# A change to a kernel

A Trainium2 kernel in raw Bass. Each change is traced through the code before it is run; then its result is given, and at the end why.

## The inputs

From the reference program:

~~~python
kernel_name = 'mk_pixart_seq_d2_seqx_r4_45ae61'
~~~

The reference program's inputs, by name, type and shape:

~~~text
x: float32 [64, 128, 256]
ctx_768: float32 [64, 128, 192]
cond_1024: float32 [64, 256]
L0_xcond_ln1_w: float32 [256]
L0_xcond_ln1_b: float32 [256]
L0_xcond_ln2_w: float32 [256]
L0_xcond_ln2_b: float32 [256]
L0_xcond_ln3_w: float32 [256]
L0_xcond_ln3_b: float32 [256]
L0_xcond_Wqkv: float32 [256, 768]
L0_xcond_bqkv: float32 [768]
L0_xcond_Wos: float32 [256, 256]
L0_xcond_bos: float32 [256]
L0_xcond_Wq: float32 [256, 256]
L0_xcond_bq: float32 [256]
L0_xcond_Wk: float32 [192, 256]
L0_xcond_bk: float32 [256]
L0_xcond_Wv: float32 [192, 256]
L0_xcond_bv: float32 [256]
L0_xcond_Woc: float32 [256, 256]
L0_xcond_boc: float32 [256]
L0_xcond_W1: float32 [256, 1024]
L0_xcond_b1: float32 [1024]
L0_xcond_W2: float32 [1024, 256]
L0_xcond_b2: float32 [256]
L0_xcond_Wmod: float32 [256, 1536]
L0_xcond_bmod: float32 [1536]
L1_xcond_ln1_w: float32 [256]
L1_xcond_ln1_b: float32 [256]
L1_xcond_g1_w: float32 [256, 256]
L1_xcond_g1_b: float32 [256]
L1_xcond_b1_w: float32 [256, 256]
L1_xcond_b1_b: float32 [256]
L1_xcond_ln2_w: float32 [256]
L1_xcond_ln2_b: float32 [256]
L1_xcond_g2_w: float32 [256, 256]
L1_xcond_g2_b: float32 [256]
L1_xcond_b2_w: float32 [256, 256]
L1_xcond_b2_b: float32 [256]
L1_xcond_sa_wq: float32 [256, 1024]
L1_xcond_sa_wkv: float32 [256, 2048]
L1_xcond_sa_wo: float32 [1024, 256]
L1_xcond_sa_bo: float32 [256]
L1_xcond_ca_lnc_w: float32 [192]
L1_xcond_ca_lnc_b: float32 [192]
L1_xcond_ca_wq: float32 [256, 1024]
L1_xcond_ca_wkv: float32 [192, 2048]
L1_xcond_ca_wo: float32 [1024, 256]
L1_xcond_ca_bo: float32 [256]
L1_xcond_ff_w1: float32 [256, 1024]
L1_xcond_ff_b1: float32 [1024]
L1_xcond_ff_w2: float32 [1024, 256]
L1_xcond_ff_b2: float32 [256]
~~~

## The kernel

This version passes the check below. Parts that the changes do not touch are left out, as marked.

~~~python
import concourse.bass as bass
from concourse import mybir
from concourse.alu_op_type import AluOpType as ALU
from collections import defaultdict, namedtuple
from contextlib import ExitStack
F = mybir.dt.float32
R = mybir.dt.float32r
ACT = mybir.ActivationFunctionType
AX = mybir.AxisListType.X
NB, T, D, CD, CH = 64, 128, 256, 192, 96
G = 4
NG = NB // G
NX = 4
NSTG = 3
NH = 3
NP0, NPT0 = 5, 6
NP1, NPT1 = 4, 4
L0 = "L0_xcond_"
L1 = "L1_xcond_"
KIND = "aafbbf"
STEP = {"a": 16, "b": 16, "f": 8}
SET = (0, 1, 2, 3, 3, 4)
CROSS = (1, 4)
ATT = {0: 0, 1: 1, 3: 2, 4: 3}
FFN = {2: 0, 5: 1}
WFF = {2: ("W1", "W2", "b1"), 5: ("f1", "f2", "ff_b1")}
T0 = {0: 45}
END = {}
# ... lines 29 to 31 left out
FIRST, LAST = T0[0] - 45, END[5] + 20
Tile = namedtuple("Tile", "n p a g b u")
Half = namedtuple("Half", "i p g b h")
Part = namedtuple("Part", "p g c i")
Batch = namedtuple("Batch", "p g b")
PLANS = (
    (("Wqkv", 128, 2, 768), ("Wos", 128, 2, 256), ("Wq", 128, 2, 256), ("Wk", CH, 2, 256), ("Wv", CH, 2, 256),
     ("Woc", 128, 2, 256), ("W1", 128, 2, 1024), ("W2", 128, 8, 256)),
    (("sq", 128, 2, 1024), ("skv", 128, 2, 2048), ("so", 128, 8, 256)),
    (("cq", 128, 2, 1024), ("ckv", CH, 2, 2048), ("co", 128, 8, 256)),
    (("f1", 128, 2, 1024), ("f2", 128, 8, 256)),
)
W = {}
# ... lines 45 to 47 left out
        W[_key] = (_off, _rows, _c, _n)
        _off += _c * _n
SOURCE = {k: L0 + k for k in ("Wqkv", "Wos", "Wq", "Wk", "Wv", "Woc", "W1", "W2")}
SOURCE.update(sq=L1 + "sa_wq", skv=L1 + "sa_wkv", so=L1 + "sa_wo", cq=L1 + "ca_wq", ckv=L1 + "ca_wkv", co=L1 + "ca_wo",
              f1=L1 + "ff_w1", f2=L1 + "ff_w2")
ROWS = {}
# ... lines 54 to 60 left out
    def __init__(self, e):
        self.e, self.seen = e, {}
    def wait_ge(self, sem, value):
        if value > self.seen.get(sem.name, 0):
            self.seen[sem.name] = value
            self.e.wait_ge(sem, value)
class Banks:
    def __init__(self):
        self.at, self.back, self.turn = {}, {}, defaultdict(int)
    def add(self, use, banks, sem, value):
        bank = banks[self.turn[banks] % len(banks)]
        self.turn[banks] += 1
        self.at[use] = bank, self.back.get(bank, (sem, 0))
        self.back[bank] = (sem, value)
    def bank(self, use):
        return self.at[use][0]
    def free(self, use):
        return self.at[use][1]
class Ring:
    def __init__(self, size):
        self.size, self.at, self.back = size, {}, []
    def add(self, use, sem, value):
        self.at[use] = len(self.back)
        self.back.append((sem, value))
    def slot(self, use):
        return self.at[use] % self.size
    def free(self, use):
        k = self.at[use] - self.size
        return self.back[k] if k >= 0 else (self.back[0][0], 0)
def schedule():
    at = defaultdict(list)
    n = half = 0
    for p, kind in enumerate(KIND):
        for g in range(NG):
# ... lines 95 to 114 left out
            if p in CROSS:
# ... lines 116 to 119 left out
                        at["c_norm", tg - 11 + b // 2].append(Batch(p, g, b))
                    at["c_root", tg - 12].append((p, g))
                for c in range(2):
                    at["c_turn", tg - (13 if p == 1 else 6) + c].append(Part(p, g, c, 0))
                    at["c_hf", tg - (12 if p == 1 else 6) + c].append(Part(p, g, c, 0))
                    at["c_split", tg - (11 if p == 1 else 5) + c].append(Part(p, g, c, 0))
            for b in range(G):
                at["bias", tg + b * (2 if kind == "a" else 1)].append(Batch(p, g, b))
            if kind == "f":
# ... lines 129 to 170 left out
    chunks = [(T0[0] - 20, "Wqkv", 0), (T0[0] - 20, "Wqkv", 1)]
    for i, key in enumerate(("Wos", "Wq", "Wk", "Wv", "Woc")):
# ... lines 173 to 175 left out
    for i, (key, c) in enumerate((("sq", 0), ("sq", 1), ("skv", 0), ("skv", 1))):
# ... lines 177 to 181 left out
    for w, (tick, key, c) in enumerate(chunks):
# ... lines 183 to 186 left out
def build(nc, a, out):
    ctx = ExitStack()
    with ctx:
        def sb(name, shape, dt=F, stack=ctx):
            return stack.enter_context(nc.sbuf_tensor(name, shape, dt))
        def sem(name):
            return ctx.enter_context(nc.semaphore("s_" + name))
        STG = [sb(f"STG{i}", [128, 1024]) for i in range(NSTG)]
        WH = sb("WH", [128, 8192], R)
        WL = sb("WL", [128, 8192], R)
        X = [sb(f"X{i}", [128, G, D]) for i in range(NX)]
        Z = sb("Z", [128, G, D])
        HF = [sb(f"HF{i}", [128, 2, 512]) for i in range(2)]
        HH = [sb(f"HH{i}", [128, 2, 512], R) for i in range(NH)]
        HL = [sb(f"HL{i}", [128, 2, 512], R) for i in range(NH)]
        NM = [sb(f"NM{i}", [128, 8]) for i in range(2)]
        NM0 = [sb(f"NM0_{i}", [128, 8]) for i in range(3)]
        RL = [sb(f"RL{i}", [128, 4]) for i in range(NP0)]
        ST = [sb(f"ST{i}", [128, G, 6]) for i in range(2)]
        MV = [sb(f"MV{i}", [128, G, 2]) for i in range(2)]
        VE = [sb(f"VE{i}", [128, G]) for i in range(2)]
        RS = [sb(f"RS{i}", [128, G]) for i in range(2)]
        CST, CMV, CVE, CRS = (sb(k, s) for k, s in (("CST", [128, G, 6]), ("CMV", [128, G, 2]), ("CVE", [128, G]), ("CRS", [128, G])))
        MODS = sb("MODS", [128, 5, 2, NB])
        MODB = sb("MODB", [128, 5, 2, NB])
        ID = sb("ID", [128, 128])
        MASK = sb("MASK", [128, 2])
        ROPE = sb("ROPE", [128, 4, 64])
        COL = sb("COL", [128, 64])
        CCOL = sb("CCOL", [CH, 4])
        MH = sb("MH", [128, G])
        TB = sb("TB", [128, 4, D])
        V = [sb(f"V{i}", [128, 512]) for i in range(3)]
        before, soft, gated, spare, first, second = (ExitStack() for _ in range(6))
        with before:
            PRO = sb("PRO", [128, 8448], stack=before)
        with soft:
            PR = [sb(f"PR{i}", [128, 512], stack=soft) for i in range(NP0)]
            PT = [sb(f"PT{i}", [128, 512], stack=soft) for i in range(NPT0)]
        with gated:
            GF = [sb(f"GF{i}", [128, 512], stack=gated) for i in range(3)]
            GL = [sb(f"GL{i}", [128, 512], R, stack=gated) for i in range(4)]
            GH = [sb(f"GH{i}", [128, 512], R, stack=gated) for i in range(4)]
# ... lines 230 to 233 left out
        sb("SHARED", [128, 512 * (NP0 + NPT0)])
        OH = [sb(f"OH{i}", [128, 2, 128], R) for i in range(3)]
        OL = [sb(f"OL{i}", [128, 2, 128], R) for i in range(3)]
        CX = [sb(f"CX{i}", [128, G, CD]) for i in range(2)]
        with first:
            AH = [sb(f"AH{i}", [128, 2, 512], R, stack=first) for i in range(2)]
            AL = [sb(f"AL{i}", [128, 2, 512], R, stack=first) for i in range(2)]
            ONES = sb("ONES", [128, 512], R, stack=first)
            BK = sb("BK", [128, 2, 256], R, stack=first)
        with second:
            KT = [sb(f"KT{i}", [128, 512], stack=second) for i in range(2)]
            OH1 = [sb(f"OH1{i}", [128, 4, 128], R, stack=second) for i in range(2)]
            OL1 = [sb(f"OL1{i}", [128, 4, 128], R, stack=second) for i in range(2)]
            ZZ = [sb(f"ZZ{i}", [128, 2, 512], stack=second) for i in range(2)]
            QT = [sb(f"QT{i}", [128, 512], stack=second) for i in range(2)]
        KBH, KBL = ([w[:, 4096 + 2048 * i:6144 + 2048 * i].rearrange("p (c e n) -> p c e n", c=2, e=2) for i in range(2)] for w in (WH, WL))
        BANKS = ctx.enter_context(nc.psum_tensor("BANKS", [128, 8, 512], F))
        PS = [BANKS[:, i, :] for i in range(8)]
        SCR = nc.dram_tensor("x_scratch", [NB, T, D], F, kind="Internal").ap()
        ROWB = PRO[0:64, 7680:7808]
        CROWB = PRO[0:4, 7808:7808 + CH]
        BKF = PRO[0:1, 7936:8448].rearrange("p (i n) -> p i n", i=2)
        CND = PRO[0:NB, 5120:5376]
        SIG = PRO[0:NB, 5376:5632]
        SIL = PRO[0:NB, 5632:5888]
        SLT = PRO[:, 5888:6016].rearrange("p (c b) -> p c b", c=2)
        CNT = PRO[:, 6016:6144].rearrange("p (c b) -> p c b", c=2)
        MOD = PRO[:, 6144:6144 + 20 * NB].rearrange("p (m b) -> p m b", m=20)
        s_ident, s_mask, s_rope, s_rows, s_crows, s_cond, s_wmod, s_wgb, s_bkin = (
            sem(k) for k in ("ident", "mask", "rope_in", "rows", "crows", "cond", "wmod", "wgb", "bkin"))
# ... lines 264 to 266 left out
        s_cin = [sem(f"cin{i}") for i in range(2)]
        s_win = [sem(f"win{i}") for i in range(NSTG)]
        s_pro_t, s_col, s_silu, s_sil, s_slt, s_mod_mm, s_mod, s_mods, s_half, s_vzero, s_bkz, s_bk = (
            sem(k) for k in ("pro_t", "col", "silu", "sil", "slt", "mod_mm", "mod", "mods", "half", "vzero", "bkz", "bk"))
        s_whi, s_wlo = sem("whi"), sem("wlo")
        s_st, s_mv, s_ve, s_rs, s_z = (sem(k) for k in ("st", "mv", "ve", "rs", "z"))
        s_cst, s_cmv, s_cve, s_crs, s_cz = (sem(k) for k in ("cst", "cmv", "cve", "crs", "cz"))
        s_turn, s_hf, s_hh, s_hl = (sem(k) for k in ("turn", "hf", "hh", "hl"))
        s_bias, s_res = sem("bias"), sem("res")
        s_q, s_ah, s_al, s_k, s_kbh, s_kbl, s_v, s_vd = (sem(k) for k in ("q", "ah", "al", "k", "kbh", "kbl", "v", "vd"))
        s_s0, s_nm0, s_s, s_nm, s_exp, s_rl, s_nrm, s_t, s_pt_a, s_pt_d, s_pv0, s_pv = (
            sem(k) for k in ("s0", "nm0", "s", "nm", "exp", "rl", "nrm", "t", "pt_a", "pt_d", "pv0", "pv"))
        s_oh, s_ol, s_y = sem("oh"), sem("ol"), sem("y")
        s_qk, s_rc, s_rt, s_zz, s_qt, s_qt_c, s_kt, s_kt_c, s_v1, s_va = (
            sem(k) for k in ("qk", "rc", "rt", "zz", "qt", "qt_copied", "kt", "kt_copied", "v1", "va"))
        s_up, s_gf, s_gh, s_gl, s_dn = (sem(k) for k in ("up", "gf", "gh", "gl", "dn"))
        at, chunks = schedule()
        ticks = range(FIRST, LAST)
        NL0 = 2 * 16 * NG
        def xq(p, g):
            return NG * p + g
        def cq(p, g):
            return (NG if p == 4 else 0) + g
        def npr(t):
            k = t.n % NL0
            return (k % NP1, k - NP1) if t.n >= NL0 else (k % NP0, k - NP0)
        def npt(t):
            k = t.n % NL0
            return (k % NPT1, k - NPT1) if t.n >= NL0 else (k % NPT0, k - NPT0)
        def pt_done(t):
            if t.n >= NL0:
                return s_pt_a, NL0 // 4 + t.n - NL0 + 1
            return (s_pt_a, t.n // 4 + 1) if t.u == 3 else (s_pt_d, 3 * (t.n // 4) + t.u + 1)
        def o_use(x):
            return NL0 // 4 + x.i
        def ffj(p, g, j):
            return 8 * (NG * FFN[p] + g) + j
        w_ready = {}
        for w, (_, key, c) in enumerate(chunks):
            w_ready[key] = w + 1
            w_ready[key, c] = w + 1
# ... lines 308 to 311 left out
        for key in ("sq", "skv"):
# ... lines 313 to 322 left out
        def last_half(p, g):
            return 8 * (NG * (ATT[p] - 2) + g) + 7
        hid, hparts = Ring(NH), {}
        tp, pj = Banks(), Ring(2)
        TWO, FOUR = (4, 5), (4, 5, 6, 7)
        for tick in ticks:
# ... lines 329 to 337 left out
        for tick in ticks:
# ... lines 339 to 369 left out
        def h_of(p, g, context=False):
            return hid.at[context, p, g], hid.slot((context, p, g))
        def wview(buf, key):
            off, rows, c, n = W[key]
            return buf[0:rows, off:off + c * n].rearrange("p (c n) -> p c n", c=c)
        def col(name, j=0):
            return COL[:, ROWS[name] + j:ROWS[name] + j + 1]
        def wchunk(key, c):
            off, rows, cc, n = W[key]
            size = 768 if key == "Wqkv" else 1024
            return rows, size * c, min(size, cc * n - size * c), off + size * c
        block = ctx.enter_context(nc.Block())
        @block.sync
        def _(e):
# ... lines 384 to 388 left out
                v = src[key] if key in src else a[key]
                n = {"bqk": 4, "b1": 8, "ff_b1": 8, "bmod": 12}.get(key, 2)
                e.dma_start(ROWB[r:r + n, :], v.rearrange("(r c) -> r c", c=128)).then_inc(s_rows, 16)
            e.dma_start(CROWB[0:2, :], a[L1 + "ca_lnc_w"].rearrange("(r c) -> r c", c=CH)).then_inc(s_crows, 16)
            e.dma_start(CROWB[2:4, :], a[L1 + "ca_lnc_b"].rearrange("(r c) -> r c", c=CH)).then_inc(s_crows, 16)
            e.dma_start(CND, a["cond_1024"]).then_inc(s_cond, 16)
            e.dma_start(PRO[:, 0:3072].rearrange("p (c n) -> p c n", c=2),
                        a[L0 + "Wmod"].rearrange("(c p) n -> p c n", p=128)).then_inc(s_wmod, 16)
            def biases(p):
                names = {0: (L0 + "bos", None), 1: (L0 + "boc", L0 + "bv"), 2: (L0 + "b2",), 3: (L1 + "sa_bo",), 4: (L1 + "ca_bo",),
                         5: (L1 + "ff_b2",)}[p]
                for i, key in enumerate(names):
                    v = a[L0 + "bqkv"][512:768] if key is None else a[key]
                    if p > 1:
                        q.wait_ge(s_bias, 64 * (p - 1))
                    e.dma_start(TB[:, 2 * (p % 2) + i, :], v.partition_broadcast(128)).then_inc(s_tb[p], 16)
            for tick in ticks:
# ... lines 406 to 421 left out
                for w, key, c in at["w_load", tick]:
                    rows, lo, m, _ = wchunk(key, c)
                    off, _, cc, n = W[key]
                    q.wait_ge(s_wlo, w - NSTG + 1)
                    if n >= 768:
                        c0, k0 = divmod(lo, n)
                        src = a[SOURCE[key]].rearrange("(c p) n -> p c n", p=rows)[:, c0, k0:k0 + m]
                        e.dma_start(STG[w % NSTG][0:rows, 0:m], src).then_inc(s_win[w % NSTG], 16)
                    else:
                        c0, c1 = lo // n, (lo + m) // n
                        src = a[SOURCE[key]].rearrange("(c p) n -> p c n", p=rows)[:, c0:c1, :]
                        e.dma_start(STG[w % NSTG][0:rows, 0:m].rearrange("p (c n) -> p c n", n=n), src).then_inc(s_win[w % NSTG], 16)
                for p, g in at["load_c", tick]:
                    u = cq(p, g)
                    if u >= 2:
                        pp, gg = (4, g - 2) if p == 4 and g >= 2 else (1, (u - 2) % NG)
                        q.wait_ge(s_turn, hparts["c_turn", Part(pp, gg, 1, 0)] + 1)
                    e.dma_start(CX[u % 2][:, :, :], a["ctx_768"][G * g:G * g + G].rearrange("b t d -> t b d")).then_inc(s_cin[u % 2], 16)
                done = [(x.p, x.g) for x in at["res0", tick] if x.b == G - 1]
                done += [(x.p, x.g) for x in at["out", tick - 1] if x.b == G - 1 and x.h == 1]
                done += [(p, g) for p, g, j in at["down", tick - 1] if j == 7]
# ... lines 443 to 450 left out
        def _(e):
            q = Queue(e)
            def three(o, pieces, first=True, last=True):
                n = len(pieces)
                for i, (lh, ll, rh, rl) in enumerate(pieces):
                    e.matmul(o, lh, rh, start=first and i == 0, stop=False)
                    e.matmul(o, lh, rl, start=False, stop=False)
                    made = e.matmul(o, ll, rh, start=False, stop=last and i == n - 1)
                return made
            def project_t(key, col0, h, rows, bank, first=True):
                wh, wl = wview(WH, key), wview(WL, key)
                s = slice(col0, col0 + 128)
                return three(bank[:, :], [(wh[:, c, s], wl[:, c, s], HH[h][0:rows, c, :], HL[h][0:rows, c, :]) for c in range(2)], first)
            def project(key, col0, width, h, rows, b, bank):
                wh, wl = wview(WH, key), wview(WL, key)
                s, cols = slice(128 * b, 128 * b + 128), slice(col0, col0 + width)
                return three(bank[:, 0:width], [(HH[h][0:rows, c, s], HL[h][0:rows, c, s], wh[:, c, cols], wl[:, c, cols]) for c in range(2)])
            def modulation(sets, done):
                for s in sets:
                    for m in (range(4 * s, 4 * s + 4) if s < 3 else [12 + 2 * (s - 3) + i for i in (0, 1, 4, 5)]):
                        if m < 12:
                            ls = [PRO[:, 1536 * c + 128 * m:1536 * c + 128 * m + 128] for c in range(2)]
                            rhs = SLT
                            q.wait_ge(s_wmod, 16)
                        else:
                            k, j = divmod(m - 12, 2)
                            ls = [PRO[:, 3072 + 512 * k + 256 * c + 128 * j:3072 + 512 * k + 256 * c + 128 * j + 128] for c in range(2)]
                            rhs = CNT
                            q.wait_ge(s_wgb, 64)
                        bank = PS[done % 4]
                        q.wait_ge(s_mod, done - 3)
                        e.matmul(bank[:, 0:NB], ls[0], rhs[:, 0, :], start=True, stop=False)
                        e.matmul(bank[:, 0:NB], ls[1], rhs[:, 1, :], start=False, stop=True).then_inc(s_mod_mm, 1)
                        done += 1
            q.wait_ge(s_ident, 16)
            q.wait_ge(s_rows, 16 * len(ROWS))
            q.wait_ge(s_crows, 32)
            e.transpose(PS[4][:, 0:64], ROWB, ID[0:64, 0:64])
            e.transpose(PS[4][0:CH, 64:68], CROWB, ID[0:4, 0:4]).then_inc(s_pro_t, 1)
            q.wait_ge(s_sil, 1)
            for c in range(2):
                e.transpose(PS[5][:, 64 * c:64 * c + 64], SIL[:, 128 * c:128 * c + 128], ID[0:64, 0:64])
# ... lines 493 to 496 left out
            for tick in ticks:
# ... lines 498 to 513 left out
                for p, g, j in at["q", tick]:
                    u, h = h_of(p, g)
                    key = "Wq" if p == 1 else "Wqkv"
                    q.wait_ge(s_hl, 2 * u + 2)
                    q.wait_ge(s_wlo, w_ready[key])
                    q.wait_ge(*tp.free(("q", p, g, j)))
                    project_t(key, 128 * j, h, 128, PS[tp.bank(("q", p, g, j))]).then_inc(s_q, 1)
                for p, g, j in at["k", tick]:
                    u, h = h_of(p, g, p == 1)
                    key, col0 = ("Wk", 0) if p == 1 else ("Wqkv", 256)
                    q.wait_ge(s_hl, 2 * u + 2)
                    q.wait_ge(s_wlo, w_ready[key])
                    q.wait_ge(s_bk, 2)
                    q.wait_ge(*tp.free(("k", p, g, j)))
                    bank = PS[tp.bank(("k", p, g, j))]
                    e.matmul(bank[:, :], BK[:, p, 128 * j:128 * j + 128], ONES[:, :], start=True, stop=False)
                    project_t(key, col0 + 128 * j, h, W[key][1], bank, False).then_inc(s_k, 1)
                for x in at["v", tick]:
                    u, h = h_of(x.p, x.g, x.p == 1)
                    key = "Wv" if x.p == 1 else "Wqkv"
                    q.wait_ge(s_hl, 2 * u + 2)
                    q.wait_ge(s_wlo, w_ready[key])
                    q.wait_ge(*tp.free(("v", x)))
                    made = project(key, 0 if x.p == 1 else 512, D, h, W[key][1], x.b, PS[tp.bank(("v", x))])
                    made.then_inc(s_v, 1)
                for x in at["pv0", tick]:
                    vi = 4 * xq(x.p, x.g) + x.b
# ... lines 541 to 599 left out
                for x in at["c_turn", tick]:
                    bank = PS[tp.bank(("c_turn", x))]
                    u = cq(x.p, x.g)
                    q.wait_ge(s_cin[u % 2], 16 * (u // 2 + 1))
                    if x.p == 4:
                        q.wait_ge(s_cz, x.g + 1)
                    q.wait_ge(*tp.free(("c_turn", x)))
                    for b in range(G):
                        made = e.transpose(bank[0:CH, 128 * b:128 * b + 128], CX[u % 2][:, b, CH * x.c:CH * x.c + CH], ID[:, :])
                    made.then_inc(s_turn, 1)
                for x in at["scores", tick]:
                    q.wait_ge(s_exp, NL0 + 2 * x.i)
# ... lines 612 to 620 left out
                for x in at["v1", tick]:
                    u, h = h_of(x.p, x.g, x.p == 4)
                    key = "ckv" if x.p == 4 else "skv"
                    q.wait_ge(s_hl, 2 * u + 2)
                    q.wait_ge(s_wlo, w_ready[key])
                    q.wait_ge(*pj.free(("v1", x.i)))
                    made = project(key, 1024 + 512 * x.h, 512, h, W[key][1], x.b, PS[pj.slot(("v1", x.i))])
                    made.then_inc(s_v1, 1)
                for x in at["out", tick]:
                    key, c0, k = ("co" if x.p == 4 else "so"), 4 * x.h, x.i % 2
# ... lines 631 to 637 left out
                for x, i in at["qk", tick]:
                    u, h = h_of(x.p, x.g, x.p == 4 and i == 1)
                    key, col0 = (("ckv" if x.p == 4 else "skv"), 512 * x.h) if i else (("cq" if x.p == 4 else "sq"), 512 * x.h)
                    q.wait_ge(s_hl, 2 * u + 2)
                    q.wait_ge(s_wlo, w_ready[key, 2] if i else w_ready[key])
                    q.wait_ge(*pj.free(("qk", x.i, i)))
                    project(key, col0, 512, h, W[key][1], x.b, PS[pj.slot(("qk", x.i, i))]).then_inc(s_qk, 1)
                for p, g, j in at["up", tick]:
                    u, h = h_of(p, g)
                    q.wait_ge(s_hl, 2 * u + 2)
                    q.wait_ge(s_wlo, w_ready[WFF[p][0]])
                    q.wait_ge(s_exp, NL0 if p == 2 else 2 * NL0)
                    q.wait_ge(*pj.free(("up", p, g, j)))
                    project_t(WFF[p][0], 128 * j, h, 128, PS[pj.slot(("up", p, g, j))]).then_inc(s_up, 1)
                for p, g, j in at["down", tick]:
                    f = ffj(p, g, j)
                    wh, wl = wview(WH, WFF[p][1]), wview(WL, WFF[p][1])
# ... lines 655 to 668 left out
        def _(e):
# ... lines 670 to 672 left out
            for tick in ticks:
# ... lines 674 to 729 left out
                    e.activation(QT[x.i % 2][:, :], PS[tp.bank(("q_turn", x.i))][:, :], ACT.Copy).then_inc(s_qt_c, 1)
                for x in at["c_hf", tick]:
                    u, _ = h_of(x.p, x.g, True)
                    o, i = HF[u % 2][0:CH, x.c, :], PS[tp.bank(("c_turn", x))][0:CH, :]
                    q.wait_ge(s_turn, hparts["c_turn", x] + 1)
                    q.wait_ge(s_hl, 2 * u + x.c - 3)
                    if x.p == 4:
# ... lines 737 to 758 left out
                    e.activation(GF[f % 3][:, :], PS[pj.slot(("up", p, g, j))][:, :], ACT.Gelu, bias=col(WFF[p][2], j)).then_inc(s_gf, 1)
                for w, key, c in at["w_split", tick]:
                    rows, _, m, o = wchunk(key, c)
                    q.wait_ge(s_win[w % NSTG], 16 * (w // NSTG + 1))
                    if (key, c) in w_free:
                        q.wait_ge(*w_free[key, c])
                    e.activation(WH[0:rows, o:o + m], STG[w % NSTG][0:rows, 0:m], ACT.Copy).then_inc(s_whi, 1)
        @block.vector
        def _(e):
            q = Queue(e)
            def modulation(sets, done):
                for s in sets:
                    for m in (range(4 * s, 4 * s + 4) if s < 3 else [12 + 2 * (s - 3) + i for i in (0, 1, 4, 5)]):
                        if m < 12:
                            bias = col("bmod", m)
                        else:
                            k, j = divmod(m - 12, 2)
                            bias = col(L1 + ("g1_b", "g2_b", "b1_b", "b2_b")[k], j)
                        q.wait_ge(s_mod_mm, done + 1)
                        e.tensor_scalar(MOD[:, m, :], PS[done % 4][:, 0:NB], bias, None, ALU.add, ALU.bypass).then_inc(s_mod, 1)
                        done += 1
                    q.wait_ge(s_mod, done)
                    for c in range(2):
                        if s < 3:
                            shift, scale = MOD[:, 4 * s + c, :], MOD[:, 4 * s + 2 + c, :]
                            w, b = col(f"{L0}ln{s + 1}_w", c), col(f"{L0}ln{s + 1}_b", c)
                        else:
                            scale, shift = MOD[:, 12 + 2 * (s - 3) + c, :], MOD[:, 16 + 2 * (s - 3) + c, :]
                            w, b = col(f"{L1}ln{s - 2}_w", c), col(f"{L1}ln{s - 2}_b", c)
                        e.tensor_scalar(MODS[:, s, c, :], scale, 1.0, w, ALU.add, ALU.mult)
                        e.tensor_scalar(MODB[:, s, c, :], scale, 1.0, b, ALU.add, ALU.mult).then_inc(s_slt, 1)
                        q.wait_ge(s_slt, 2 + 2 * s + c)
                        made = e.tensor_tensor(MODB[:, s, c, :], MODB[:, s, c, :], shift, ALU.add)
                    made.then_inc(s_mods, 1)
# ... lines 793 to 798 left out
            e.tensor_tensor(SIL, CND, SIG, ALU.mult).then_inc(s_sil, 1)
            q.wait_ge(s_pro_t, 1)
            e.tensor_copy(COL[:, :], PS[4][:, 0:64])
            e.tensor_copy(CCOL[:, :], PS[4][0:CH, 64:68]).then_inc(s_col, 1)
            q.wait_ge(s_col, 1)
            q.wait_ge(s_pro_t, 2)
            e.tensor_copy(CNT, PS[5][:, 128:256].rearrange("p (c b) -> p c b", c=2))
            e.tensor_copy(SLT, PS[5][:, 0:128].rearrange("p (c b) -> p c b", c=2)).then_inc(s_slt, 1)
            modulation([0], 0)
            for tick in ticks:
# ... lines 809 to 834 left out
                        q.wait_ge(s_y, o_use(x) + 1)
                        q.wait_ge(s_bias, 4 * u + x.b + 1)
                        e.tensor_tensor(xb, PS[7][:, 0:D], xb, ALU.add).then_inc(s_res, 1)
                for x in at["v_out", tick]:
                    vi = 4 * xq(x.p, x.g) + x.b
                    bank = PS[tp.bank(("v", x))]
                    q.wait_ge(s_v, vi + 1)
# ... lines 842 to 910 left out
                    e.tensor_scalar(VE[u % 2][:, :], MV[u % 2][:, :, 1], 1e-5, None, ALU.add, ALU.bypass).then_inc(s_ve, 1)
                for x in at["c_stats", tick]:
                    u = cq(x.p, x.g)
                    q.wait_ge(s_cin[u % 2], 16 * (u // 2 + 1))
                    e.bn_stats(CST[:, x.b, :], CX[u % 2][:, x.b, :]).then_inc(s_cst, 1)
                    q.wait_ge(s_cst, 4 * x.g + x.b + 1)
                    e.bn_aggr(CMV[:, x.b, :], CST[:, x.b, :]).then_inc(s_cmv, 1)
                for x in at["c_norm", tick]:
# ... lines 919 to 927 left out
                for x in at["c_split", tick]:
                    u, k = h_of(x.p, x.g, True)
                    q.wait_ge(s_hf, hparts["c_turn", x] + 1)
                    q.wait_ge(*hid.free((True, x.p, x.g)))
                    e.tensor_copy(HH[k][0:CH, x.c, :], HF[u % 2][0:CH, x.c, :]).then_inc(s_hh, 1)
                for x, i in at["qk", tick]:
                    bank = PS[pj.slot(("qk", x.i, i))]
                    p3 = bank[:, :].rearrange("p (h d) -> p h d", h=8)
# ... lines 936 to 964 left out
        def _(e):
# ... lines 966 to 971 left out
            for tick in ticks:
# ... lines 973 to 980 left out
                for x in at["c_split", tick]:
                    u, k = h_of(x.p, x.g, True)
                    q.wait_ge(s_hh, 2 * u + x.c + 1)
                    e.tensor_tensor(HL[k][0:CH, x.c, :], HF[u % 2][0:CH, x.c, :], HH[k][0:CH, x.c, :].bitcast(F), ALU.subtract).then_inc(s_hl, 1)
                for x, i in at["qk", tick]:
                    z = ZZ[x.i % 2][:, i, :]
                    q.wait_ge(s_rt, 2 * x.i + i + 1)
# ... lines 988 to 1007 left out
_INS = ["x", "ctx_768", "cond_1024"] + [L0 + k for k in (
# ... lines 1009 to 1012 left out
def _constants():
    import numpy as np
    f = np.float32
    inv = (f(1.0) / np.power(f(10000.0), np.arange(0, 64, 2, dtype=f) / f(64))).astype(f)
    ang = (np.arange(128, dtype=f)[:, None] * inv[None, :]).astype(f).astype(np.float64)
    s, c = np.sin(ang), np.cos(ang)
    cs = np.repeat(c, 2, axis=1)
    sn = np.stack([-s, s], axis=-1).reshape(128, 64)
    rope = np.stack([cs / 8, sn / 8, cs, sn], axis=1).astype(f)
    mask = (0.25 * (np.arange(128)[:, None] // 16 % 2 == np.arange(2)[None, :])).astype(f)
    return {"c_ident": np.eye(128, dtype=f), "c_mask": mask, "c_rope": rope}
def kernel(**inputs):
# ... lines 1025 to 1029 left out
    for name, arr in [(n, inputs[n]) for n in _INS] + list(_constants().items()):
        arr = np.ascontiguousarray(arr)
        arrays["in_" + name] = arr
        aps[name] = nc.dram_tensor("in_" + name, arr.shape, mybir.dt.from_np(arr.dtype), kind="ExternalInput").ap()
    out = nc.dram_tensor("out_0", (NB, T, D), F, kind="ExternalOutput").ap()
# ... lines 1035 to 1038 left out
~~~

## The check

Each version is built for the chip and then run in the instruction-level simulator with its race detector on. The run must end, and the outputs must be finite and agree with the reference within bounds. A version can fail by a data race, a semaphore race, a deadlock, NaN or inf, wrong values, a read of memory that it has not written, or a refusal by the build. The simulator fills memory that was never written with NaN and refuses most reads of bytes that still belong to an earlier tile.

## Change 1, to the kernel above

~~~diff
--- before.py
+++ after.py
@@ -7,7 +7,7 @@
 R = mybir.dt.float32r
 ACT = mybir.ActivationFunctionType
 AX = mybir.AxisListType.X
-NB, T, D, CD, CH = 64, 128, 256, 192, 96
+NB, T, D, CD = 64, 128, 256, 192
 G = 4
 NG = NB // G
 NX = 4
@@ -15,6 +15,7 @@
 NH = 3
 NP0, NPT0 = 5, 6
 NP1, NPT1 = 4, 4
+CONTEXT = ("Wk", "Wv", "ckv")
 L0 = "L0_xcond_"
 L1 = "L1_xcond_"
 KIND = "aafbbf"
@@ -35,10 +36,10 @@
 Part = namedtuple("Part", "p g c i")
 Batch = namedtuple("Batch", "p g b")
 PLANS = (
-    (("Wqkv", 128, 2, 768), ("Wos", 128, 2, 256), ("Wq", 128, 2, 256), ("Wk", CH, 2, 256), ("Wv", CH, 2, 256),
+    (("Wqkv", 128, 2, 768), ("Wos", 128, 2, 256), ("Wq", 128, 2, 256), ("Wk", 128, 2, 256), ("Wv", 128, 2, 256),
      ("Woc", 128, 2, 256), ("W1", 128, 2, 1024), ("W2", 128, 8, 256)),
     (("sq", 128, 2, 1024), ("skv", 128, 2, 2048), ("so", 128, 8, 256)),
-    (("cq", 128, 2, 1024), ("ckv", CH, 2, 2048), ("co", 128, 8, 256)),
+    (("cq", 128, 2, 1024), ("ckv", 128, 2, 2048), ("co", 128, 8, 256)),
     (("f1", 128, 2, 1024), ("f2", 128, 8, 256)),
 )
 W = {}
@@ -120,9 +121,10 @@
                         at["c_norm", tg - 11 + b // 2].append(Batch(p, g, b))
                     at["c_root", tg - 12].append((p, g))
                 for c in range(2):
-                    at["c_turn", tg - (13 if p == 1 else 6) + c].append(Part(p, g, c, 0))
-                    at["c_hf", tg - (12 if p == 1 else 6) + c].append(Part(p, g, c, 0))
-                    at["c_split", tg - (11 if p == 1 else 5) + c].append(Part(p, g, c, 0))
+                    at["c_turn", tg - (14 if p == 1 else 6) + c].append(Part(p, g, c, 0))
+                    at["c_hf", tg - (13 if p == 1 else 6) + c].append(Part(p, g, c, 0))
+                    at["c_split", tg - (12 if p == 1 else 5) + c].append(Part(p, g, c, 0))
+                at["c_merge", tg - (10 if p == 1 else 3)].append((p, g))
             for b in range(G):
                 at["bias", tg + b * (2 if kind == "a" else 1)].append(Batch(p, g, b))
             if kind == "f":
@@ -213,7 +215,7 @@
         MASK = sb("MASK", [128, 2])
         ROPE = sb("ROPE", [128, 4, 64])
         COL = sb("COL", [128, 64])
-        CCOL = sb("CCOL", [CH, 4])
+        CCOL = sb("CCOL", [128, 4])
         MH = sb("MH", [128, G])
         TB = sb("TB", [128, 4, D])
         V = [sb(f"V{i}", [128, 512]) for i in range(3)]
@@ -234,7 +236,7 @@
         sb("SHARED", [128, 512 * (NP0 + NPT0)])
         OH = [sb(f"OH{i}", [128, 2, 128], R) for i in range(3)]
         OL = [sb(f"OL{i}", [128, 2, 128], R) for i in range(3)]
-        CX = [sb(f"CX{i}", [128, G, CD]) for i in range(2)]
+        CX = [sb(f"CX{i}", [128, G, 256]) for i in range(2)]
         with first:
             AH = [sb(f"AH{i}", [128, 2, 512], R, stack=first) for i in range(2)]
             AL = [sb(f"AL{i}", [128, 2, 512], R, stack=first) for i in range(2)]
@@ -251,7 +253,7 @@
         PS = [BANKS[:, i, :] for i in range(8)]
         SCR = nc.dram_tensor("x_scratch", [NB, T, D], F, kind="Internal").ap()
         ROWB = PRO[0:64, 7680:7808]
-        CROWB = PRO[0:4, 7808:7808 + CH]
+        CROWB = PRO[0:4, 7808:7936]
         BKF = PRO[0:1, 7936:8448].rearrange("p (i n) -> p i n", i=2)
         CND = PRO[0:NB, 5120:5376]
         SIG = PRO[0:NB, 5376:5632]
@@ -271,7 +273,7 @@
         s_whi, s_wlo = sem("whi"), sem("wlo")
         s_st, s_mv, s_ve, s_rs, s_z = (sem(k) for k in ("st", "mv", "ve", "rs", "z"))
         s_cst, s_cmv, s_cve, s_crs, s_cz = (sem(k) for k in ("cst", "cmv", "cve", "crs", "cz"))
-        s_turn, s_hf, s_hh, s_hl = (sem(k) for k in ("turn", "hf", "hh", "hl"))
+        s_turn, s_hf, s_hh, s_hl, s_hm = (sem(k) for k in ("turn", "hf", "hh", "hl", "hm"))
         s_bias, s_res = sem("bias"), sem("res")
         s_q, s_ah, s_al, s_k, s_kbh, s_kbl, s_v, s_vd = (sem(k) for k in ("q", "ah", "al", "k", "kbh", "kbl", "v", "vd"))
         s_s0, s_nm0, s_s, s_nm, s_exp, s_rl, s_nrm, s_t, s_pt_a, s_pt_d, s_pv0, s_pv = (
@@ -301,6 +303,10 @@
             return NL0 // 4 + x.i
         def ffj(p, g, j):
             return 8 * (NG * FFN[p] + g) + j
+        arrived, came = {}, [0] * NSTG
+        for w, (_, key, c) in enumerate(chunks):
+            came[w % NSTG] += 16 * {"Wk": 3, "Wv": 3, "ckv": 1 + c // 2}.get(key, 1)
+            arrived[w] = came[w % NSTG]
         w_ready = {}
         for w, (_, key, c) in enumerate(chunks):
             w_ready[key] = w + 1
@@ -389,8 +395,10 @@
                 v = src[key] if key in src else a[key]
                 n = {"bqk": 4, "b1": 8, "ff_b1": 8, "bmod": 12}.get(key, 2)
                 e.dma_start(ROWB[r:r + n, :], v.rearrange("(r c) -> r c", c=128)).then_inc(s_rows, 16)
-            e.dma_start(CROWB[0:2, :], a[L1 + "ca_lnc_w"].rearrange("(r c) -> r c", c=CH)).then_inc(s_crows, 16)
-            e.dma_start(CROWB[2:4, :], a[L1 + "ca_lnc_b"].rearrange("(r c) -> r c", c=CH)).then_inc(s_crows, 16)
+            for r, key in ((0, L1 + "ca_lnc_w"), (2, L1 + "ca_lnc_b")):
+                e.dma_start(CROWB[r:r + 1, :], a[key][0:128].unsqueeze(0)).then_inc(s_crows, 16)
+                for i in range(2):
+                    e.dma_start(CROWB[r + 1:r + 2, 64 * i:64 * i + 64], a[key][128:CD].unsqueeze(0)).then_inc(s_crows, 16)
             e.dma_start(CND, a["cond_1024"]).then_inc(s_cond, 16)
             e.dma_start(PRO[:, 0:3072].rearrange("p (c n) -> p c n", c=2),
                         a[L0 + "Wmod"].rearrange("(c p) n -> p c n", p=128)).then_inc(s_wmod, 16)
@@ -423,20 +431,34 @@
                     rows, lo, m, _ = wchunk(key, c)
                     off, _, cc, n = W[key]
                     q.wait_ge(s_wlo, w - NSTG + 1)
-                    if n >= 768:
+                    stage, ready = STG[w % NSTG], s_win[w % NSTG]
+                    if key == "ckv":
+                        c0, k0 = divmod(lo, n)
+                        if c0 == 0:
+                            e.dma_start(stage[:, 0:m], a[SOURCE[key]][0:128, k0:k0 + m]).then_inc(ready, 16)
+                        else:
+                            e.dma_start(stage[0:64, 0:m], a[SOURCE[key]][128:CD, k0:k0 + m]).then_inc(ready, 16)
+                            e.dma_start(stage[64:128, 0:m], a[SOURCE[key]][128:CD, k0:k0 + m]).then_inc(ready, 16)
+                    elif key in CONTEXT:
+                        e.dma_start(stage[:, 0:n], a[SOURCE[key]][0:128, :]).then_inc(ready, 16)
+                        e.dma_start(stage[0:64, n:2 * n], a[SOURCE[key]][128:CD, :]).then_inc(ready, 16)
+                        e.dma_start(stage[64:128, n:2 * n], a[SOURCE[key]][128:CD, :]).then_inc(ready, 16)
+                    elif n >= 768:
                         c0, k0 = divmod(lo, n)
                         src = a[SOURCE[key]].rearrange("(c p) n -> p c n", p=rows)[:, c0, k0:k0 + m]
-                        e.dma_start(STG[w % NSTG][0:rows, 0:m], src).then_inc(s_win[w % NSTG], 16)
+                        e.dma_start(stage[0:rows, 0:m], src).then_inc(ready, 16)
                     else:
                         c0, c1 = lo // n, (lo + m) // n
                         src = a[SOURCE[key]].rearrange("(c p) n -> p c n", p=rows)[:, c0:c1, :]
-                        e.dma_start(STG[w % NSTG][0:rows, 0:m].rearrange("p (c n) -> p c n", n=n), src).then_inc(s_win[w % NSTG], 16)
+                        e.dma_start(stage[0:rows, 0:m].rearrange("p (c n) -> p c n", n=n), src).then_inc(ready, 16)
                 for p, g in at["load_c", tick]:
                     u = cq(p, g)
                     if u >= 2:
                         pp, gg = (4, g - 2) if p == 4 and g >= 2 else (1, (u - 2) % NG)
                         q.wait_ge(s_turn, hparts["c_turn", Part(pp, gg, 1, 0)] + 1)
-                    e.dma_start(CX[u % 2][:, :, :], a["ctx_768"][G * g:G * g + G].rearrange("b t d -> t b d")).then_inc(s_cin[u % 2], 16)
+                    src = a["ctx_768"][G * g:G * g + G].rearrange("b t d -> t b d")
+                    e.dma_start(CX[u % 2][:, :, 0:CD], src).then_inc(s_cin[u % 2], 16)
+                    e.dma_start(CX[u % 2][:, :, CD:256], src[:, :, 128:CD]).then_inc(s_cin[u % 2], 16)
                 done = [(x.p, x.g) for x in at["res0", tick] if x.b == G - 1]
                 done += [(x.p, x.g) for x in at["out", tick - 1] if x.b == G - 1 and x.h == 1]
                 done += [(p, g) for p, g, j in at["down", tick - 1] if j == 7]
@@ -457,14 +479,23 @@
                     e.matmul(o, lh, rl, start=False, stop=False)
                     made = e.matmul(o, ll, rh, start=False, stop=last and i == n - 1)
                 return made
-            def project_t(key, col0, h, rows, bank, first=True):
+            def project_t(key, col0, h, bank, first=True):
                 wh, wl = wview(WH, key), wview(WL, key)
                 s = slice(col0, col0 + 128)
-                return three(bank[:, :], [(wh[:, c, s], wl[:, c, s], HH[h][0:rows, c, :], HL[h][0:rows, c, :]) for c in range(2)], first)
-            def project(key, col0, width, h, rows, b, bank):
+                if key not in CONTEXT:
+                    return three(bank[:, :], [(wh[:, c, s], wl[:, c, s], HH[h][:, c, :], HL[h][:, c, :]) for c in range(2)], first)
+                three(bank[:, :], [(wh[:, 0, s], wl[:, 0, s], HH[h][:, 0, :], HL[h][:, 0, :])], first, False)
+                e.matmul(bank[:, :], wh[:, 1, s], HH[h][:, 1, :], start=False, stop=False)
+                return e.matmul(bank[:, :], wl[:, 1, s], HH[h][:, 1, :], start=False, stop=True)
+            def project(key, col0, width, h, b, bank):
                 wh, wl = wview(WH, key), wview(WL, key)
                 s, cols = slice(128 * b, 128 * b + 128), slice(col0, col0 + width)
-                return three(bank[:, 0:width], [(HH[h][0:rows, c, s], HL[h][0:rows, c, s], wh[:, c, cols], wl[:, c, cols]) for c in range(2)])
+                o = bank[:, 0:width]
+                if key not in CONTEXT:
+                    return three(o, [(HH[h][:, c, s], HL[h][:, c, s], wh[:, c, cols], wl[:, c, cols]) for c in range(2)])
+                three(o, [(HH[h][:, 0, s], HL[h][:, 0, s], wh[:, 0, cols], wl[:, 0, cols])], True, False)
+                e.matmul(o, HH[h][:, 1, s], wh[:, 1, cols], start=False, stop=False)
+                return e.matmul(o, HH[h][:, 1, s], wl[:, 1, cols], start=False, stop=True)
             def modulation(sets, done):
                 for s in sets:
                     for m in (range(4 * s, 4 * s + 4) if s < 3 else [12 + 2 * (s - 3) + i for i in (0, 1, 4, 5)]):
@@ -484,9 +515,9 @@
                         done += 1
             q.wait_ge(s_ident, 16)
             q.wait_ge(s_rows, 16 * len(ROWS))
-            q.wait_ge(s_crows, 32)
+            q.wait_ge(s_crows, 96)
             e.transpose(PS[4][:, 0:64], ROWB, ID[0:64, 0:64])
-            e.transpose(PS[4][0:CH, 64:68], CROWB, ID[0:4, 0:4]).then_inc(s_pro_t, 1)
+            e.transpose(PS[4][:, 64:68], CROWB, ID[0:4, 0:4]).then_inc(s_pro_t, 1)
             q.wait_ge(s_sil, 1)
             for c in range(2):
                 e.transpose(PS[5][:, 64 * c:64 * c + 64], SIL[:, 128 * c:128 * c + 128], ID[0:64, 0:64])
@@ -517,24 +548,28 @@
                     q.wait_ge(s_hl, 2 * u + 2)
                     q.wait_ge(s_wlo, w_ready[key])
                     q.wait_ge(*tp.free(("q", p, g, j)))
-                    project_t(key, 128 * j, h, 128, PS[tp.bank(("q", p, g, j))]).then_inc(s_q, 1)
+                    project_t(key, 128 * j, h, PS[tp.bank(("q", p, g, j))]).then_inc(s_q, 1)
                 for p, g, j in at["k", tick]:
                     u, h = h_of(p, g, p == 1)
                     key, col0 = ("Wk", 0) if p == 1 else ("Wqkv", 256)
                     q.wait_ge(s_hl, 2 * u + 2)
                     q.wait_ge(s_wlo, w_ready[key])
                     q.wait_ge(s_bk, 2)
+                    if p == 1:
+                        q.wait_ge(s_hm, cq(p, g) + 1)
                     q.wait_ge(*tp.free(("k", p, g, j)))
                     bank = PS[tp.bank(("k", p, g, j))]
                     e.matmul(bank[:, :], BK[:, p, 128 * j:128 * j + 128], ONES[:, :], start=True, stop=False)
-                    project_t(key, col0 + 128 * j, h, W[key][1], bank, False).then_inc(s_k, 1)
+                    project_t(key, col0 + 128 * j, h, bank, False).then_inc(s_k, 1)
                 for x in at["v", tick]:
                     u, h = h_of(x.p, x.g, x.p == 1)
                     key = "Wv" if x.p == 1 else "Wqkv"
                     q.wait_ge(s_hl, 2 * u + 2)
+                    if x.p == 1:
+                        q.wait_ge(s_hm, cq(x.p, x.g) + 1)
                     q.wait_ge(s_wlo, w_ready[key])
                     q.wait_ge(*tp.free(("v", x)))
-                    made = project(key, 0 if x.p == 1 else 512, D, h, W[key][1], x.b, PS[tp.bank(("v", x))])
+                    made = project(key, 0 if x.p == 1 else 512, D, h, x.b, PS[tp.bank(("v", x))])
                     made.then_inc(s_v, 1)
                 for x in at["pv0", tick]:
                     vi = 4 * xq(x.p, x.g) + x.b
@@ -600,12 +635,12 @@
                 for x in at["c_turn", tick]:
                     bank = PS[tp.bank(("c_turn", x))]
                     u = cq(x.p, x.g)
-                    q.wait_ge(s_cin[u % 2], 16 * (u // 2 + 1))
+                    q.wait_ge(s_cin[u % 2], 32 * (u // 2 + 1))
                     if x.p == 4:
                         q.wait_ge(s_cz, x.g + 1)
                     q.wait_ge(*tp.free(("c_turn", x)))
                     for b in range(G):
-                        made = e.transpose(bank[0:CH, 128 * b:128 * b + 128], CX[u % 2][:, b, CH * x.c:CH * x.c + CH], ID[:, :])
+                        made = e.transpose(bank[:, 128 * b:128 * b + 128], CX[u % 2][:, b, 128 * x.c:128 * x.c + 128], ID[:, :])
                     made.then_inc(s_turn, 1)
                 for x in at["scores", tick]:
                     q.wait_ge(s_exp, NL0 + 2 * x.i)
@@ -622,9 +657,11 @@
                     u, h = h_of(x.p, x.g, x.p == 4)
                     key = "ckv" if x.p == 4 else "skv"
                     q.wait_ge(s_hl, 2 * u + 2)
+                    if x.p == 4:
+                        q.wait_ge(s_hm, cq(x.p, x.g) + 1)
                     q.wait_ge(s_wlo, w_ready[key])
                     q.wait_ge(*pj.free(("v1", x.i)))
-                    made = project(key, 1024 + 512 * x.h, 512, h, W[key][1], x.b, PS[pj.slot(("v1", x.i))])
+                    made = project(key, 1024 + 512 * x.h, 512, h, x.b, PS[pj.slot(("v1", x.i))])
                     made.then_inc(s_v1, 1)
                 for x in at["out", tick]:
                     key, c0, k = ("co" if x.p == 4 else "so"), 4 * x.h, x.i % 2
@@ -639,16 +676,18 @@
                     u, h = h_of(x.p, x.g, x.p == 4 and i == 1)
                     key, col0 = (("ckv" if x.p == 4 else "skv"), 512 * x.h) if i else (("cq" if x.p == 4 else "sq"), 512 * x.h)
                     q.wait_ge(s_hl, 2 * u + 2)
+                    if x.p == 4 and i == 1:
+                        q.wait_ge(s_hm, cq(x.p, x.g) + 1)
                     q.wait_ge(s_wlo, w_ready[key, 2] if i else w_ready[key])
                     q.wait_ge(*pj.free(("qk", x.i, i)))
-                    project(key, col0, 512, h, W[key][1], x.b, PS[pj.slot(("qk", x.i, i))]).then_inc(s_qk, 1)
+                    project(key, col0, 512, h, x.b, PS[pj.slot(("qk", x.i, i))]).then_inc(s_qk, 1)
                 for p, g, j in at["up", tick]:
                     u, h = h_of(p, g)
                     q.wait_ge(s_hl, 2 * u + 2)
                     q.wait_ge(s_wlo, w_ready[WFF[p][0]])
                     q.wait_ge(s_exp, NL0 if p == 2 else 2 * NL0)
                     q.wait_ge(*pj.free(("up", p, g, j)))
-                    project_t(WFF[p][0], 128 * j, h, 128, PS[pj.slot(("up", p, g, j))]).then_inc(s_up, 1)
+                    project_t(WFF[p][0], 128 * j, h, PS[pj.slot(("up", p, g, j))]).then_inc(s_up, 1)
                 for p, g, j in at["down", tick]:
                     f = ffj(p, g, j)
                     wh, wl = wview(WH, WFF[p][1]), wview(WL, WFF[p][1])
@@ -730,7 +769,7 @@
                     e.activation(QT[x.i % 2][:, :], PS[tp.bank(("q_turn", x.i))][:, :], ACT.Copy).then_inc(s_qt_c, 1)
                 for x in at["c_hf", tick]:
                     u, _ = h_of(x.p, x.g, True)
-                    o, i = HF[u % 2][0:CH, x.c, :], PS[tp.bank(("c_turn", x))][0:CH, :]
+                    o, i = HF[u % 2][:, x.c, :], PS[tp.bank(("c_turn", x))][:, :]
                     q.wait_ge(s_turn, hparts["c_turn", x] + 1)
                     q.wait_ge(s_hl, 2 * u + x.c - 3)
                     if x.p == 4:
@@ -759,7 +798,7 @@
                     e.activation(GF[f % 3][:, :], PS[pj.slot(("up", p, g, j))][:, :], ACT.Gelu, bias=col(WFF[p][2], j)).then_inc(s_gf, 1)
                 for w, key, c in at["w_split", tick]:
                     rows, _, m, o = wchunk(key, c)
-                    q.wait_ge(s_win[w % NSTG], 16 * (w // NSTG + 1))
+                    q.wait_ge(s_win[w % NSTG], arrived[w])
                     if (key, c) in w_free:
                         q.wait_ge(*w_free[key, c])
                     e.activation(WH[0:rows, o:o + m], STG[w % NSTG][0:rows, 0:m], ACT.Copy).then_inc(s_whi, 1)
@@ -799,7 +838,7 @@
             e.tensor_tensor(SIL, CND, SIG, ALU.mult).then_inc(s_sil, 1)
             q.wait_ge(s_pro_t, 1)
             e.tensor_copy(COL[:, :], PS[4][:, 0:64])
-            e.tensor_copy(CCOL[:, :], PS[4][0:CH, 64:68]).then_inc(s_col, 1)
+            e.tensor_copy(CCOL[:, :], PS[4][:, 64:68]).then_inc(s_col, 1)
             q.wait_ge(s_col, 1)
             q.wait_ge(s_pro_t, 2)
             e.tensor_copy(CNT, PS[5][:, 128:256].rearrange("p (c b) -> p c b", c=2))
@@ -835,6 +874,10 @@
                         q.wait_ge(s_y, o_use(x) + 1)
                         q.wait_ge(s_bias, 4 * u + x.b + 1)
                         e.tensor_tensor(xb, PS[7][:, 0:D], xb, ALU.add).then_inc(s_res, 1)
+                for p, g in at["c_merge", tick]:
+                    u, k = h_of(p, g, True)
+                    q.wait_ge(s_hl, 2 * u + 2)
+                    e.tensor_copy(HH[k][64:128, 1, :], HL[k][64:128, 1, :].bitcast(F)).then_inc(s_hm, 1)
                 for x in at["v_out", tick]:
                     vi = 4 * xq(x.p, x.g) + x.b
                     bank = PS[tp.bank(("v", x))]
@@ -911,8 +954,8 @@
                     e.tensor_scalar(VE[u % 2][:, :], MV[u % 2][:, :, 1], 1e-5, None, ALU.add, ALU.bypass).then_inc(s_ve, 1)
                 for x in at["c_stats", tick]:
                     u = cq(x.p, x.g)
-                    q.wait_ge(s_cin[u % 2], 16 * (u // 2 + 1))
-                    e.bn_stats(CST[:, x.b, :], CX[u % 2][:, x.b, :]).then_inc(s_cst, 1)
+                    q.wait_ge(s_cin[u % 2], 32 * (u // 2 + 1))
+                    e.bn_stats(CST[:, x.b, :], CX[u % 2][:, x.b, 0:CD]).then_inc(s_cst, 1)
                     q.wait_ge(s_cst, 4 * x.g + x.b + 1)
                     e.bn_aggr(CMV[:, x.b, :], CST[:, x.b, :]).then_inc(s_cmv, 1)
                 for x in at["c_norm", tick]:
@@ -929,7 +972,7 @@
                     u, k = h_of(x.p, x.g, True)
                     q.wait_ge(s_hf, hparts["c_turn", x] + 1)
                     q.wait_ge(*hid.free((True, x.p, x.g)))
-                    e.tensor_copy(HH[k][0:CH, x.c, :], HF[u % 2][0:CH, x.c, :]).then_inc(s_hh, 1)
+                    e.tensor_copy(HH[k][:, x.c, :], HF[u % 2][:, x.c, :]).then_inc(s_hh, 1)
                 for x, i in at["qk", tick]:
                     bank = PS[pj.slot(("qk", x.i, i))]
                     p3 = bank[:, :].rearrange("p (h d) -> p h d", h=8)
@@ -981,7 +1024,7 @@
                 for x in at["c_split", tick]:
                     u, k = h_of(x.p, x.g, True)
                     q.wait_ge(s_hh, 2 * u + x.c + 1)
-                    e.tensor_tensor(HL[k][0:CH, x.c, :], HF[u % 2][0:CH, x.c, :], HH[k][0:CH, x.c, :].bitcast(F), ALU.subtract).then_inc(s_hl, 1)
+                    e.tensor_tensor(HL[k][:, x.c, :], HF[u % 2][:, x.c, :], HH[k][:, x.c, :].bitcast(F), ALU.subtract).then_inc(s_hl, 1)
                 for x, i in at["qk", tick]:
                     z = ZZ[x.i % 2][:, i, :]
                     q.wait_ge(s_rt, 2 * x.i + i + 1)
~~~

### Trace

1. Hunks in order.
   - `CH` goes and `CONTEXT` arrives. `Wk`, `Wv` and `ckv` get 128 rows.
   - For p=1, `c_turn`/`c_hf`/`c_split` move one tick earlier. `c_merge` is added at tg-10 (p=1) or tg-3 (p=4).
   - `CCOL` becomes [128,4], `CX` [128,4,256], `CROWB` 128 columns wide.
   - Semaphore `s_hm` is new, and `arrived` counts `s_win`.
   - Sync: `CROWB` takes six DMAs, context weights one to three each, `CX` two.
   - PE: `project_t`/`project` take a two-matmul path for chunk 1 of context weights, four readers wait on `s_hm`, and `c_turn` spans 128 rows.
   - ACT, DVE and GpSimd: full-height context operands, `s_cin` waits in steps of 32, the `c_merge` copy.

2. Is the arithmetic still the same product? Feature columns 128..191 sit in `CX` columns 128..191 and again in 192..255. The chunk-1 transpose therefore gives partitions 0..63 and 64..127 the same 64 features. After the split, `HH` holds hi and `HL` holds lo in both halves. The merge puts lo into `HH[k][64:128, 1, :]`. Weight rows 64..127 of chunk 1 repeat rows 128..191 of the source. `wh` times `HH` is then Whi·hi + Whi·lo, and `wl` times `HH` is Wlo·hi + Wlo·lo. Chunk 0 keeps three terms. No term is lost, and one small one is gained.

3. Accumulation flags: for `k`, the bias matmul has `start=True`, `three(..., first, False)` runs with first=False, and the last matmul has `stop=True`. For `project`, start is on the first matmul only. Every group has one start in its bank, as the Trainium skill's PSUM page asks.

4. Weight staging counts. `Wk`: `wchunk` gives min(1024, 512)=512, one chunk, three DMAs, 48. `ckv`: lo = 0, 1024, 2048, 3072, so c0 = 0, 0, 1, 1 and DMA counts are 1, 1, 2, 2, equal to `1 + c//2`. `arrived[w]` accumulates per stage. Can a partial sum from a later chunk fill an earlier wait? Chunk w+3 on the same stage is issued only after `q.wait_ge(s_wlo, w - NSTG + 1)`, which for w+3 asks for w+1, meaning chunk w has been consumed. The DMA page's warning on shared semaphores is met because each wait is for the full total.

5. `CROWB`: per key 16 + 2·16 = 48, two keys 96, matching `q.wait_ge(s_crows, 96)`. Row 1 is filled at columns 0..63 and 64..127, so all 4×128 elements are written before the transpose. `CCOL` columns remain weight 0, weight 1, bias 0, bias 1. Columns 7808..7935 stop where `BKF` begins at 7936.

6. `CX` loads. u=0: 32 on `s_cin[0]`, wait 32·1. u=2: 64 after the `s_turn` wait for u=0's part 1. u=31: wait 32·16=512 on `s_cin[1]`. The two DMAs of a load write disjoint columns, 0..191 and 192..255. `bn_stats` reads `0:CD`, so duplicates do not enter the statistics. `c_norm`'s body is left out; whether it covers all 256 columns rests on its slice.

7. Space, bytes per partition. STG 12288, WH and WL 65536, X 16384, Z 4096, HF 8192, HH and HL 24576: 131072. Small statistics 720 gives 131792. MODS and MODB 5120 gives 136912. ID, MASK, ROPE, COL, CCOL, MH 1832 gives 138744. TB and V 10240 gives 148984. SHARED 22528 gives 171512. OH and OL 6144 gives 177656. CX 8192 gives 185848. The larger overlay, `second`, 24576 gives 210424. Against about 208 KiB there remain about 2,400, enough for padding of the small tensors; any allocation in lines 230 to 233 is unseen.

8. Does the wider `CX` newly overlap `PRO`? `PRO` runs from 148984 to 182776. `CX[0]` begins at 177656, element 7168 of `PRO`, as before, but now reaches 8192 instead of 7936, so it covers half of `BKF`. The first `load_c` has no printed wait for u<2. It belongs to p=1. Every p=0 `k` projection has `q.wait_ge(s_bk, 2)`, so both `BK` rows, derived from `BKF`, exist before p=0 produces results, and the sync queue's `done` list follows those results. The exact waits are in lines 443 to 450, left out; the start at 7168 was already covered by the old layout.

9. The merge as a race. Its write to `HH` follows `q.wait_ge(s_hl, 2 * u + 2)`, so GpSimd has finished reading the hi half and writing lo. Readers are `k`/`v` at p=1, `v1` at p=4 and `qk` with i=1 at p=4; each waits `s_hm` at `cq(p, g) + 1`. Counts: p=1 g=0 gives 1, g=15 gives 16, p=4 g=0 gives 17, g=15 gives 32, matching the merge order. Can the next tenant of the slot overtake? Its `split` waits `hid.free`, a release by readers that had waited `s_hm`. GpSimd's overwrite of `HL` waits `s_hh` from that later DVE copy.

10. Operand rules: the merge is a VectorE copy with one SBUF input, starting at partition 64 in and out, so it is not an instruction with two SBUF inputs in different quadrants, which the two-quadrant hang starts from. It reads `HL` as fp32 and writes an `R` tile, as the old split did. The GpSimd subtract touches SBUF only. Transposes write 128 fp32 columns at offsets 0..384 of one bank.

11. Could the new wait close a cycle? At tg-10 DVE merges; the second split ran at tg-11, whose GpSimd work depends on DVE of tg-11. For p=4, splits run at tg-5 and tg-4, merge at tg-3. The hazard is a PE reader placed in the merge's own tick while DVE, ahead of the merge, waits on `s_y` from later PE work. The ticks of `k`, `v` and `qk` are in lines left out. The added tick for p=1 leaves the merge where the second split stood.

12. Does the shift disturb counters? `hid`, `tp` and `hparts` are rebuilt from the tick lists, so slots and totals follow the new order; lines 329 to 369 are not printed. Context parts must stay adjacent in `s_hl` order, which the shift by one tick for both parts preserves unless another split falls between.

13. Weighing: no printed line yields a fault. The riskiest new access is the DVE overwrite of `HH[k][64:128, 1, :]`, closed before by `s_hl` and after by `s_hm` at all four readers. Residual risk lies in the unseen ticks and in `c_norm`. The forecast is a pass.

Verdict before the run: it passes the check (chance of passing: 75 in 100).

### Result

The version passed the check. It also gave the right result on a Trainium2 chip.

## Why change 1 passed

A near version failed with a data race:

~~~text
RaceCondition: Serialization hazard (Pool instruction with Q7 core 4 reading SBUF partitions 64-79 then Pool instruction with Q7 core 0 reading SBUF partitions 64-79): the earlier instruction is Pool instruction #373 and engine Pool is only synchronized with Pool instructions through #368 when the current instruction issues; two Q7 cores both reading, or both writing, the same 16 SBUF partitions at the same time can corrupt data and hang the Pool engine (seen on trn2 hardware). Make the Pool engine wait for the earlier instruction's completion before it issues the current one.
Earlier instruction:
[cut]
~~~

From that version to this one (the hunks that bear on the fault; 2 others are left out):

~~~diff
--- before.py
+++ after.py
@@ -555,4 +556,6 @@
                     q.wait_ge(s_wlo, w_ready[key])
                     q.wait_ge(s_bk, 2)
+                    if p == 1:
+                        q.wait_ge(s_hm, cq(p, g) + 1)
                     q.wait_ge(*tp.free(("k", p, g, j)))
                     bank = PS[tp.bank(("k", p, g, j))]
@@ -563,4 +566,6 @@
                     key = "Wv" if x.p == 1 else "Wqkv"
                     q.wait_ge(s_hl, 2 * u + 2)
+                    if x.p == 1:
+                        q.wait_ge(s_hm, cq(x.p, x.g) + 1)
                     q.wait_ge(s_wlo, w_ready[key])
                     q.wait_ge(*tp.free(("v", x)))
@@ -653,4 +658,6 @@
                     key = "ckv" if x.p == 4 else "skv"
                     q.wait_ge(s_hl, 2 * u + 2)
+                    if x.p == 4:
+                        q.wait_ge(s_hm, cq(x.p, x.g) + 1)
                     q.wait_ge(s_wlo, w_ready[key])
                     q.wait_ge(*pj.free(("v1", x.i)))
@@ -670,4 +677,6 @@
                     key, col0 = (("ckv" if x.p == 4 else "skv"), 512 * x.h) if i else (("cq" if x.p == 4 else "sq"), 512 * x.h)
                     q.wait_ge(s_hl, 2 * u + 2)
+                    if x.p == 4 and i == 1:
+                        q.wait_ge(s_hm, cq(x.p, x.g) + 1)
                     q.wait_ge(s_wlo, w_ready[key, 2] if i else w_ready[key])
                     q.wait_ge(*pj.free(("qk", x.i, i)))
@@ -866,4 +875,8 @@
                         q.wait_ge(s_bias, 4 * u + x.b + 1)
                         e.tensor_tensor(xb, PS[7][:, 0:D], xb, ALU.add).then_inc(s_res, 1)
+                for p, g in at["c_merge", tick]:
+                    u, k = h_of(p, g, True)
+                    q.wait_ge(s_hl, 2 * u + 2)
+                    e.tensor_copy(HH[k][64:128, 1, :], HL[k][64:128, 1, :].bitcast(F)).then_inc(s_hm, 1)
                 for x in at["v_out", tick]:
                     vi = 4 * xq(x.p, x.g) + x.b
@@ -1012,6 +1025,5 @@
                     u, k = h_of(x.p, x.g, True)
                     q.wait_ge(s_hh, 2 * u + x.c + 1)
-                    low, r = (HH[k], slice(64, 128)) if x.c else (HL[k], slice(0, 128))
-                    e.tensor_tensor(low[r, x.c, :], HF[u % 2][r, x.c, :], HH[k][r, x.c, :].bitcast(F), ALU.subtract).then_inc(s_hl, 1)
+                    e.tensor_tensor(HL[k][:, x.c, :], HF[u % 2][:, x.c, :], HH[k][:, x.c, :].bitcast(F), ALU.subtract).then_inc(s_hl, 1)
                 for x, i in at["qk", tick]:
                     z = ZZ[x.i % 2][:, i, :]
~~~

The easiest place to break it was the GpSimd subtract in `c_split`. The Trainium skill's GPSIMD page says consecutive Pool instructions are no barrier between Q7 cores. The message, which has both core 4 and core 0 reading partitions 64-79, shows that the cores are counted from an operand's start partition. It adds that two cores reading the same 16 partitions at once is a hazard.

The near version used `slice(64, 128)` for `x.c` = 1, so core 0 served partitions 64-79. A Pool instruction starting at partition 0 gives those to core 4. That is the reported pair, with Pool #373 unwaited (synchronized only through #368). The earlier instruction is cut off; likely it is the preceding `x.c` = 0 split, or another Pool instruction starting at 0. The wait on `s_hh` follows a DVE copy and does not order Pool behind #373.

Here the split is `HL[k][:, x.c, :]` for both parts, so core 4 keeps 64-79 each time. The half-height work moved to VectorE: `e.tensor_copy(HH[k][64:128, 1, :], HL[k][64:128, 1, :].bitcast(F)).then_inc(s_hm, 1)`, behind `q.wait_ge(s_hl, 2 * u + 2)`. The changed `k`, `v`, `v1` and `qk` readers wait on `s_hm`. The chip run also gave the right result.

The trace in hindsight. The forecast was right. Steps 9 and 10 decided it: step 9 closed the merge by `s_hl` and `s_hm`, and its counts 1, 16, 17 and 32 recount correctly. The byte total 210424, the roughly 2,400 left, and `PRO` elements 7168 and 8192 also recount.

The gap is in step 10: it noted that the subtract is in SBUF but did not ask which Q7 core serves which partitions, the risk the near version met.

Steps 6, 8, 11 and 12 rested on left-out lines: `c_norm`'s columns, the waits before the first `load_c`, the readers' ticks, and how `hid` and `hparts` are rebuilt. The pass settles those doubts for this schedule.

To carry over. When a change gives a GpSimd compute instruction a new start partition, count the Q7 cores from that start and check whether a neighbouring Pool instruction with another start touches the same 16 partitions without a wait on its completion.
